# Compressed interaction network over gathered embeddings, followed by a top MLP

A Trainium2 kernel in raw Bass, and a series of changes to it. Each change is traced through the code, then its result is given.

The kernel processes eight batches of 128 rows in sixteen half-batch stages. GpSimd gathers embeddings, TensorE transposes them, and the result goes through `xT` in DRAM and back into `xk`, `xs` and `xr`. VectorE multiplies features by features, or by `h1` and `h2`, into the ring `z`; tiles of kind D or G are split into `zh` and `zl` by ScalarE with VectorE or GpSimd, and TensorE contracts every tile with the layer weights into `curA` or `curB`. ScalarE applies bias and relu in `take0`, `take1` and `take2`, VectorE sums into `zA` and `zB`, and a three-layer MLP ends the kernel. Ordering between engines comes from counting semaphores such as `z_ready`, `hi_ready`, `lo_dve`, `lo_pool`, `z_used` and `read0` to `read2`; a head of 27 tiles precedes the loop over pairs of 94 tiles.

## The inputs

The reference program's inputs, by name, type and shape:

~~~text
dense_ctx: float32 [1024, 16]
ids: int32 [1024, 39]
tbl_0: float32 [125000, 16]
tbl_1: float32 [1000, 16]
tbl_2: float32 [1250, 16]
tbl_3: float32 [12500, 16]
tbl_4: float32 [1000, 16]
tbl_5: float32 [12500, 16]
tbl_6: float32 [125000, 16]
tbl_7: float32 [1000, 16]
tbl_8: float32 [125000, 16]
tbl_9: float32 [125000, 16]
tbl_10: float32 [12500, 16]
tbl_11: float32 [12500, 16]
tbl_12: float32 [1000, 16]
tbl_13: float32 [125000, 16]
tbl_14: float32 [1250, 16]
tbl_15: float32 [1250, 16]
tbl_16: float32 [12500, 16]
tbl_17: float32 [125000, 16]
tbl_18: float32 [125000, 16]
tbl_19: float32 [1250, 16]
tbl_20: float32 [1000, 16]
tbl_21: float32 [12500, 16]
tbl_22: float32 [125000, 16]
tbl_23: float32 [1250, 16]
tbl_24: float32 [12500, 16]
tbl_25: float32 [125000, 16]
tbl_26: float32 [12500, 16]
tbl_27: float32 [1000, 16]
tbl_28: float32 [1000, 16]
tbl_29: float32 [125000, 16]
tbl_30: float32 [1250, 16]
tbl_31: float32 [12500, 16]
tbl_32: float32 [125000, 16]
tbl_33: float32 [1250, 16]
tbl_34: float32 [1250, 16]
tbl_35: float32 [12500, 16]
tbl_36: float32 [1250, 16]
tbl_37: float32 [1250, 16]
tbl_38: float32 [125000, 16]
W_top1: float32 [272, 512]
b_top1: float32 [512]
W_top2: float32 [512, 256]
b_top2: float32 [256]
W_top3: float32 [256, 1]
L0_rec_W0: float32 [1521, 128]
L0_rec_W1: float32 [2496, 128]
L0_rec_W2: float32 [2496, 128]
L0_rec_b0: float32 [128]
L0_rec_b1: float32 [128]
L0_rec_b2: float32 [128]
~~~

## The kernel

This version passes the check below.

~~~python
from contextlib import ExitStack
import concourse.bass as bass
from concourse import mybir
F32 = mybir.dt.float32
I32 = mybir.dt.int32
U32 = mybir.dt.uint32
ALU = mybir.AluOpType
ACT = mybir.ActivationFunctionType
AX = mybir.AxisListType
P = 128
B, F, D, L = 1024, 39, 16, 128
H = L // 2
NB = B // P
HD = D // 2
N = HD * P
BK = 512
NBK = N // BK
NST = 2 * NB
K = 3
SH = (F + 1) // 2
T0 = -(-SH // K)
R0 = K * F
XR = F + T0 * K - 1
T1 = -(-F // 2)
DN = 16
M1, M2 = 512, 256
F32R = mybir.dt.float32r
KINDS0 = "FDFGFDF"
KINDS1 = "GFDFGFGFDFGFGDFGFDGF"
KINDS = {0: KINDS0, 1: KINDS1, 2: KINDS1}
ROUND = T0 + 2 * T1
PAIR = 2 * ROUND
HEAD = T0 + T1
ROUND_KINDS = KINDS[0] + KINDS[2] + KINDS[1]
HEAD_KINDS = KINDS[0] + KINDS[1]
PAIR_KINDS = ROUND_KINDS + ROUND_KINDS
LAST_KINDS = ROUND_KINDS + KINDS[2]
RING = 5
SPLIT_RING = 4
XS_RING = 4
LAG_SUB = 2
LAG_READ = 3
def kind(kinds, i):
    return kinds[i] if i >= 0 else HEAD_KINDS[i + HEAD]
def splits(kinds, i, which="DG"):
    if i >= 0:
        return sum(k in which for k in kinds[:i + 1])
    return -sum(k in which for k in HEAD_KINDS[i + 1 + HEAD:])
def total(which, j):
    return sum(k in which for k in HEAD_KINDS) + j * sum(k in which for k in PAIR_KINDS)
def slot(i):
    return i % RING if i >= 0 else (PAIR + i) % RING
def split_slot(kinds, i):
    n = splits(kinds, i) - 1
    return n % SPLIT_RING if n >= 0 else (splits(PAIR_KINDS, PAIR - 1) + n) % SPLIT_RING
def before(i):
    m = i - 1
    while slot(m) != slot(i):
        m -= 1
    return m
def split_before(kinds, i):
    m = i - 1
    while m >= -HEAD and (kind(kinds, m) == "F" or split_slot(kinds, m) != split_slot(kinds, i)):
        m -= 1
    return m if m >= -HEAD else None
def start(j):
    return HEAD + PAIR * j
def rows1(t):
    return P if 2 * t + 1 < F else H
def which_tile(kinds, i):
    if i < 0:
        i += HEAD
        return (0, i) if i < T0 else (1, i - T0)
    if kinds is LAST_KINDS and i >= ROUND:
        return 2, i - ROUND
    i %= ROUND
    return (0, i) if i < T0 else (2, i - T0) if i < T0 + T1 else (1, i - T0 - T1)
def cin_tower(nc, dense, ids, tables, w_top1, b_top1, w_top2, b_top2, w_top3, w0, w1, w2, b0, b1, b2, out):
    xT = nc.dram_tensor("xT", [NB, 2, XR, N], F32, kind="Internal").ap()
    w0_cols = nc.dram_tensor("w0_cols", [F, XR, L], F32, kind="Internal").ap()
    w0_rows = nc.dram_tensor("w0_rows", [XR, F, L], F32, kind="Internal").ap()
    with ExitStack() as ctx:
        def sb(name, shape, dt=F32):
            return ctx.enter_context(nc.sbuf_tensor(name, shape, dt))
        def sem(name):
            return ctx.enter_context(nc.semaphore(name))
        curA, curB, h1, h2 = [ctx.enter_context(nc.psum_tensor(n, [P, N], F32)) for n in ("curA", "curB", "h1", "h2")]
        ident = sb("ident", [P, P])
        idx = sb("idx", [P, F], I32)
        emb = sb("emb", [P, F * D])
        xk = sb("xk", [R0, N])
        xs = sb("xs", [R0, XS_RING, N])
        xr = sb("xr", [P, T1, N])
        z = sb("z", [P, RING, N])
        zh = sb("zh", [P, SPLIT_RING, N], F32R)
        zl = sb("zl", [P, SPLIT_RING, N], F32R)
        direct = sb("direct", [P, N])
        last = sb("last", [P, N])
        xc = last[0:F, :]
        zA = sb("zA", [P, B])
        zB = sb("zB", [P, B])
        part = sb("part", [P, P])
        bias0 = sb("bias0", [P, 1])
        bias1 = sb("bias1", [P, 1])
        bias2 = sb("bias2", [P, 1])
        bt1 = sb("bt1", [P, M1 // P])
        bt2 = sb("bt2", [P, M2 // P])
        wt3 = sb("wt3", [P, M2 // P])
        wf = {n: sb(f"wf{n}", [P, KINDS[n].count("F"), L]) for n in KINDS}
        wh = {n: sb(f"wh{n}", [P, len(KINDS[n]) - KINDS[n].count("F"), L], F32R) for n in KINDS}
        wl = {n: sb(f"wl{n}", [P, len(KINDS[n]) - KINDS[n].count("F"), L], F32R) for n in KINDS}
        def full_at(n, t):
            return KINDS[n][:t].count("F")
        def split_at(n, t):
            return t - full_at(n, t)
        per = N // L
        stage = {0: xr[:, 0:1, :].rearrange("p a (t l) -> p (a t) l", l=L)[:, 0:T0, :],
                 1: xr[:, 2:2 + -(-T1 // per), :].rearrange("p a (t l) -> p (a t) l", l=L)[:, 0:T1, :],
                 2: xr[:, 5:5 + -(-T1 // per), :].rearrange("p a (t l) -> p (a t) l", l=L)[:, 0:T1, :]}
        w0t = xr[:, 1:2, :].rearrange("p a (t l) -> p (a t) l", l=L)[:, 0:T0, :]
        emb1 = zB[:, 0:F * D]
        hid1 = xr[:, 0:M1 // P, :]
        hid2 = xr[:, 4:4 + M2 // P, :]
        y = xr[0:1, 6, :]
        wA = xr[:, 7, 0:M1]
        wB = xr[:, 7, M1:2 * M1]
        wC = xr[0:DN, 8, 0:M1]
        wt2 = xr[:, 9, :].rearrange("p (k n) -> p k n", n=M2)
        zC = xr[0:DN, 10, :]
        dn = xr[:, 8, M1:M1 + NB * DN].rearrange("p (j c) -> p j c", c=DN)
        TOP_SLOTS = 11
        ident_zeroed = sem("ident_zeroed")
        ident_ready = sem("ident_ready")
        idx_loaded = sem("idx_loaded")
        gathered = sem("gathered")
        emb_copied = sem("emb_copied")
        small_loaded = sem("small_loaded")
        weights_loaded = sem("weights_loaded")
        w0_copied = sem("w0_copied")
        w0_zeroed = sem("w0_zeroed")
        w0_loaded = sem("w0_loaded")
        w0_summed = sem("w0_summed")
        w_hi = sem("w_hi")
        w_lo = sem("w_lo")
        transposed = sem("transposed")
        xc_copied = sem("xc_copied")
        xT_written = [sem(f"xT_written{h}") for h in range(2)]
        xk_loaded = sem("xk_loaded")
        xs_loaded = [sem(f"xs_loaded{r}") for r in range(XS_RING)]
        xr_loaded = [sem(f"xr_loaded{q}") for q in range(T1 // 2)]
        z_ready = sem("z_ready")
        hi_ready = sem("hi_ready")
        lo_dve = sem("lo_dve")
        lo_pool = sem("lo_pool")
        z_used = sem("z_used")
        read0 = sem("read0")
        read1 = sem("read1")
        read2 = sem("read2")
        sum_done = sem("sum_done")
        add_done = sem("add_done")
        top_loaded = sem("top_loaded")
        dense_loaded = sem("dense_loaded")
        dense_turned = sem("dense_turned")
        dense_copied = sem("dense_copied")
        top_done = sem("top_done")
        top_read = sem("top_read")
        out_written = sem("out_written")
        block = ctx.enter_context(nc.Block())
        @block.gpsimd
        def _(pool):
            def load_ids(b):
                pool.dma_start(idx[:, :], ids[bass.ds(b * P, P), :]).then_inc(idx_loaded, 16)
            def gather(f, to):
                nc.gpsimd.indirect_dma_start(
                    out=to[:, f * D:(f + 1) * D], out_offset=None, in_=tables[f],
                    in_offset=bass.IndirectOffsetOnAxis(ap=idx[:, f:f + 1].bitcast(U32), axis=0),
                ).then_inc(gathered, 16)
            def subtract(kinds, j, i):
                if kind(kinds, i) == "G":
                    n, t = which_tile(kinds, i)
                    r = R0 if n == 0 else rows1(t)
                    q = split_slot(kinds, i)
                    pool.wait_ge(hi_ready, total("DG", j) + splits(kinds, i))
                    nc.gpsimd.tensor_tensor(zl[0:r, q, :], z[0:r, slot(i), :], zh[0:r, q, :],
                                            ALU.subtract).then_inc(lo_pool, 1)
            load_ids(0)
            nc.gpsimd.memset(ident[:], 1.0).then_inc(ident_zeroed, 1)
            pool.wait_ge(idx_loaded, 16)
            for f in range(F):
                gather(f, emb)
            pool.wait_ge(ident_zeroed, 1)
            nc.gpsimd.affine_select(out=ident[:], in_=ident[:], compare_op=ALU.is_equal, fill=0.0, base=0,
                                    pattern=[[-1, P]], channel_multiplier=1).then_inc(ident_ready, 1)
            pool.wait_ge(gathered, 16 * F)
            load_ids(1)
            pool.wait_ge(idx_loaded, 32)
            f = 0
            while f < F - HEAD:
                gather(f, emb1)
                f += 1
            for i in range(-HEAD, 0):
                gather(f, emb1)
                f += 1
                subtract(PAIR_KINDS, 0, i)
            def turn(kinds, j, gathers):
                f = 0
                first, lead = 22, 4
                step = (PAIR - 1 - first - lead) / F
                for i in range(len(kinds)):
                    subtract(kinds, j, i)
                    if gathers and i == first:
                        pool.wait_ge(gathered, 16 * F * (j + 2))
                        pool.wait_ge(transposed, 4 * (j + 2))
                        load_ids(j + 2)
                    if gathers and i == first + lead:
                        pool.wait_ge(idx_loaded, 16 * (j + 3))
                        pool.nop(nofuse=True)
                    while gathers and f < F and i >= first + lead + f * step:
                        gather(f, emb)
                        f += 1
                assert not gathers or f == F
            with pool.Fori(0, NB - 2) as j:
                turn(PAIR_KINDS, j, True)
            turn(PAIR_KINDS, NB - 2, False)
            turn(LAST_KINDS, NB - 1, False)
        @block.sync
        def _(sp):
            w0v = w0.rearrange("(f g) l -> f g l", f=F)
            sp.dma_start(w0_cols[:, 0:F, :], w0v).then_inc(w0_copied, 16)
            sp.dma_start(w0_cols[:, F:XR, :], w0v[:, 0:XR - F, :]).then_inc(w0_copied, 16)
            sp.dma_start(w0_rows[0:F, :, :], w0v).then_inc(w0_copied, 16)
            sp.dma_start(w0_rows[F:XR, :, :], w0v[0:XR - F, :, :]).then_inc(w0_copied, 16)
            full = P * (T1 - 1)
            for w, n, cols in ((w1, 1, ((0, H, H), (H, 0, H))), (w2, 2, ((0, 0, L),))):
                for to, fr, m in cols:
                    sp.dma_start(stage[n][:, 0:T1 - 1, to:to + m],
                                 w[0:full, fr:fr + m].rearrange("(t p) l -> p t l", p=P)).then_inc(weights_loaded, 16)
                    sp.dma_start(stage[n][0:H, T1 - 1, to:to + m],
                                 w[full:full + H, fr:fr + m]).then_inc(weights_loaded, 16)
            with nc.allow_non_contiguous_dma(reason="a few small columns"):
                sp.dma_start(bias0[:, :], b0.rearrange("(l o) -> l o", o=1)).then_inc(small_loaded, 16)
                b1v = b1.rearrange("(l o) -> l o", o=1)
                sp.dma_start(bias1[0:H, :], b1v[H:L, :]).then_inc(small_loaded, 16)
                sp.dma_start(bias1[H:L, :], b1v[0:H, :]).then_inc(small_loaded, 16)
                sp.dma_start(bias2[:, :], b2.rearrange("(l o) -> l o", o=1)).then_inc(small_loaded, 16)
                sp.dma_start(bt1[:, :], b_top1.rearrange("(m p) -> p m", p=P)).then_inc(small_loaded, 16)
                sp.dma_start(bt2[:, :], b_top2.rearrange("(m p) -> p m", p=P)).then_inc(small_loaded, 16)
                sp.dma_start(wt3[:, :], w_top3.rearrange("(m p) o -> p (m o)", p=P)).then_inc(small_loaded, 16)
            sp.wait_ge(w0_copied, 64)
            sp.wait_ge(w0_zeroed, 1)
            for t in range(T0):
                for k in range(K):
                    s = K * t + k
                    if s < SH:
                        cols = bass.AP(w0_cols.tensor, s * L, [[(XR + 1) * L, F], [1, L]])
                        sp.dma_start(stage[0][k:R0:K, t, :], cols).then_inc(w0_loaded, 16)
                    if 0 < s < SH:
                        rows = bass.AP(w0_rows.tensor, s * F * L, [[(F + 1) * L, F], [1, L]])
                        sp.dma_start(w0t[k:R0:K, t, :], rows).then_inc(w0_loaded, 16)
            def load_xk(b, half):
                for k in range(K):
                    src = bass.AP(xT.tensor, (2 * b + half) * XR * N, [[N, F], [1, N]])
                    sp.dma_start(xk[k:R0:K, :], src).then_inc(xk_loaded, 16)
            def load_xs(t, b, half):
                for k in range(K):
                    src = bass.AP(xT.tensor, ((2 * b + half) * XR + K * t + k) * N, [[N, F], [1, N]])
                    sp.dma_start(xs[k:R0:K, t % XS_RING, :], src).then_inc(xs_loaded[t % XS_RING], 16)
            def load_xr(q, b, half):
                for par in range(2):
                    n = 2 if 4 * q + 2 + par < F else 1
                    src = bass.AP(xT.tensor, ((2 * b + half) * XR + 4 * q + par) * N, [[0, H], [2 * N, n], [1, N]])
                    sp.dma_start(xr[par * H:par * H + H, 2 * q:2 * q + n, :], src).then_inc(xr_loaded[q], 16)
            def first_xs(b, half):
                load_xk(b, half)
                for t in range(XS_RING):
                    load_xs(t, b, half)
            def round_loads(s, j, i, b, half, b2, half2):
                for t in range(XS_RING, T0):
                    sp.wait_ge(z_ready, start(j) + i + t - XS_RING + 1)
                    load_xs(t, b, half)
                for q in range(T1 // 2):
                    sp.wait_ge(z_ready, start(j) + i + T0 + 2 * q + 2)
                    load_xr(q, b, half)
                if b2 is not None:
                    sp.wait_ge(xT_written[half2], 32 * (b2 + 1))
                    first_xs(b2, half2)
            sp.wait_ge(xT_written[0], 32)
            first_xs(0, 0)
            sp.wait_ge(w_lo, sum(len(k) - k.count("F") for k in KINDS.values()))
            sp.wait_ge(w_hi, sum(len(k) for k in KINDS.values()))
            for t in range(XS_RING, T0):
                sp.wait_ge(z_ready, t - XS_RING + 1)
                load_xs(t, 0, 0)
                load_xr(t - XS_RING, 0, 0)
            for q in range(T0 - XS_RING, T1 // 2):
                load_xr(q, 0, 0)
            sp.wait_ge(z_ready, T0)
            sp.wait_ge(xT_written[1], 32)
            first_xs(0, 1)
            with sp.Fori(0, NB - 1) as j:
                round_loads(2 * j, j, 0, j, 1, j + 1, 0)
                round_loads(2 * j + 1, j, ROUND, j + 1, 0, j + 1, 1)
            round_loads(NST - 2, NB - 1, 0, NB - 1, 1, None, None)
            sp.wait_ge(z_ready, start(NB - 1) + ROUND + 9)
            sp.dma_start(dn, dense.rearrange("(j p) c -> p j c", p=P)).then_inc(dense_loaded, 16)
            sp.wait_ge(z_ready, start(NB - 1) + ROUND + TOP_SLOTS)
            sp.dma_start(wA[0:H, :], w_top1[H:2 * H, :]).then_inc(top_loaded, 16)
            sp.dma_start(wA[H:P, :], w_top1[0:H, :]).then_inc(top_loaded, 16)
            sp.dma_start(wB[:, :], w_top1[P:2 * P, :]).then_inc(top_loaded, 16)
            sp.dma_start(wC[:, :], w_top1[2 * P:2 * P + DN, :]).then_inc(top_loaded, 16)
            sp.dma_start(wt2[:, :, :], w_top2.rearrange("(k p) n -> p k n", p=P)).then_inc(top_loaded, 16)
            sp.wait_ge(top_read, 14)
            sp.dma_start(out.rearrange("b o -> o b"), y).then_inc(out_written, 16)
            sp.wait_ge(out_written, 16)
        @block.vector
        def _(dve):
            nc.vector.memset(xr[:, 0:2, :], 0.0).then_inc(w0_zeroed, 1)
            def weight_lo(n, t, m):
                dve.wait_ge(w_hi, m + 1)
                dst, q = wl[n], split_at(n, t)
                nc.vector.tensor_tensor(dst[:, q, :], stage[n][:, t, :], wh[n][:, q, :], ALU.subtract).then_inc(w_lo, 1)
            dve.wait_ge(w0_loaded, 16 * (2 * SH - 1))
            nc.vector.tensor_tensor(stage[0], stage[0], w0t, ALU.add).then_inc(w0_summed, 1)
            m = 0
            for n in (1, 2, 0):
                for t in range(len(KINDS[n])):
                    if KINDS[n][t] != "F":
                        weight_lo(n, t, m)
                    m += 1
            def product(kinds, j, i, s):
                n, t = which_tile(kinds, i)
                m = before(i)
                if m >= -HEAD and kind(kinds, m) == "G":
                    dve.wait_ge(lo_pool, total("G", j) + splits(kinds, m, "G"))
                if m >= -HEAD and kind(kinds, m) == "D":
                    dve.wait_ge(lo_dve, total("D", j) + splits(kinds, m, "D"))
                if m >= -HEAD and kind(kinds, m) == "F":
                    dve.wait_ge(z_used, start(j) + m + 1)
                if n == 0:
                    if t == 0:
                        dve.wait_ge(xk_loaded, 16 * K * (s + 1))
                    r, loads = t % XS_RING, len(range(t % XS_RING, T0, XS_RING))
                    dve.wait_ge(xs_loaded[r], 16 * K * (loads * s + t // XS_RING + 1))
                    nc.vector.tensor_tensor(z[0:R0, slot(i), :], xk[:, :], xs[:, r, :], ALU.mult).then_inc(z_ready, 1)
                else:
                    if t == 0 and n == 1:
                        dve.wait_ge(read0, 3 * (s + 1))
                    if t == 0 and n == 2:
                        dve.wait_ge(read1, 3 * (s + 1))
                    if t % 2 == 0 and n == 1:
                        dve.wait_ge(xr_loaded[t // 2], 32 * (s + 1))
                    r, h = rows1(t), h1 if n == 1 else h2
                    nc.vector.tensor_tensor(z[0:r, slot(i), :], xr[0:r, t, :], h[0:r, :], ALU.mult).then_inc(z_ready, 1)
            def subtract(kinds, j, i):
                if i >= -HEAD and kind(kinds, i) == "D":
                    n, t = which_tile(kinds, i)
                    r = R0 if n == 0 else rows1(t)
                    q = split_slot(kinds, i)
                    dve.wait_ge(hi_ready, total("DG", j) + splits(kinds, i))
                    nc.vector.tensor_tensor(zl[0:r, q, :], z[0:r, slot(i), :], zh[0:r, q, :],
                                            ALU.subtract).then_inc(lo_dve, 1)
            def sum_d(src, s, half, b, which, total_):
                dst = total_[:, bass.ds(b * P, P)]
                if half and which == 1:
                    dve.wait_ge(add_done, 2 * b + 1)
                nc.vector.tensor_reduce(part[:] if half else dst, src[:].rearrange("p (d b) -> p b d", d=HD),
                                        AX.X, ALU.add).then_inc(sum_done, 1)
                if half:
                    dve.wait_ge(sum_done, 2 * s + 1 + which)
                    nc.vector.tensor_tensor(dst, dst, part[:], ALU.add).then_inc(add_done, 1)
            def round_(kinds, s, j, i0, b, half):
                for u in range(ROUND):
                    i = i0 + u
                    if u == T0:
                        dve.wait_ge(read1, 3 * (s + 1))
                        sum_d(direct, s, half, b, 0, zA)
                    if u == T0 + T1 + 8:
                        dve.wait_ge(read2, s + 1)
                        sum_d(last, s, half, b, 1, zB)
                    product(kinds, j, i, s if T0 <= u < T0 + T1 else s + 1)
                    subtract(kinds, j, i - LAG_SUB)
            for i in range(-HEAD, -T1):
                product(PAIR_KINDS, 0, i, 0)
                subtract(PAIR_KINDS, 0, i - LAG_SUB)
            for i in range(-T1 - LAG_SUB, -T1):
                subtract(PAIR_KINDS, 0, i)
            for i in range(-T1, 0):
                product(PAIR_KINDS, 0, i, 0)
                if i - LAG_SUB >= -T1:
                    subtract(PAIR_KINDS, 0, i - LAG_SUB)
            with dve.Fori(0, NB - 1) as j:
                round_(PAIR_KINDS, 2 * j, j, 0, j, 0)
                round_(PAIR_KINDS, 2 * j + 1, j, ROUND, j, 1)
            round_(LAST_KINDS, NST - 2, NB - 1, 0, NB - 1, 0)
            for i in range(ROUND - LAG_SUB, ROUND):
                subtract(LAST_KINDS, NB - 1, i)
            for i in range(ROUND, ROUND + T1 + LAG_SUB):
                if i < ROUND + T1:
                    product(LAST_KINDS, NB - 1, i, NST - 1)
                if i - LAG_SUB >= ROUND:
                    subtract(LAST_KINDS, NB - 1, i - LAG_SUB)
            dve.wait_ge(read1, 3 * NST)
            sum_d(direct, NST - 1, 1, NB - 1, 0, zA)
            dve.wait_ge(read2, NST)
            sum_d(last, NST - 1, 1, NB - 1, 1, zB)
        @block.scalar
        def _(act):
            def weight_hi(n, t):
                if KINDS[n][t] == "F":
                    dst = wf[n][:, full_at(n, t), :]
                else:
                    dst = wh[n][:, split_at(n, t), :]
                r = P if n == 0 else rows1(t)
                nc.scalar.activation(dst[0:r, :], stage[n][0:r, t, :], ACT.Copy).then_inc(w_hi, 1)
            act.wait_ge(weights_loaded, 16 * 6)
            for n in (1, 2, 0):
                if n == 0:
                    act.wait_ge(w0_summed, 1)
                for t in range(len(KINDS[n])):
                    weight_hi(n, t)
            def hi(kinds, j, i):
                if kind(kinds, i) != "F":
                    n, t = which_tile(kinds, i)
                    r = R0 if n == 0 else rows1(t)
                    act.wait_ge(z_ready, start(j) + i + 1)
                    m = split_before(kinds, i)
                    if m is not None:
                        act.wait_ge(z_used, start(j) + m + 1)
                    nc.scalar.activation(zh[0:r, split_slot(kinds, i), :], z[0:r, slot(i), :],
                                         ACT.Copy).then_inc(hi_ready, 1)
            def copy_xc(b, half, cur):
                if half == 1:
                    act.wait_ge(xT_written[0], 32 * (b + 1))
                elif b is not 0:
                    act.wait_ge(xT_written[1], 32 * b)
                for r in range(2):
                    act.wait_ge(transposed, 4 * b + 2 * half + r + 1)
                    nc.scalar.activation(xc[:, r * BK:(r + 1) * BK], cur[0:F, r * BK:(r + 1) * BK],
                                         ACT.Copy).then_inc(xc_copied, 1)
                act.wait_ge(xc_copied, 4 * b + 2 * half + 2)
                to = xT[bass.ds(b, 1), half, :, :].rearrange("o f c -> (o f) c")
                act.dma_start(to[0:F, :], xc[:, :]).then_inc(xT_written[half], 16)
                act.dma_start(to[F:XR, :], xc[0:XR - F, :]).then_inc(xT_written[half], 16)
            def relu(dst, src, bias, done):
                nc.scalar.activation(dst, src, ACT.Relu, bias=bias).then_inc(done, 1)
            def take0(s, cur):
                relu(h1[0:H, :], cur[0:H, :], bias0[0:H, :], read0)
                relu(h1[H:P, :], cur[0:H, :], bias0[0:H, :], read0)
                if s is not 0:
                    act.wait_ge(sum_done, 2 * s - 1)
                relu(direct[H:P, :], cur[H:P, :], bias0[H:P, :], read0)
            def take1(cur):
                relu(h2[0:H, :], cur[H:P, :], bias1[H:P, :], read1)
                relu(h2[H:P, :], cur[H:P, :], bias1[H:P, :], read1)
                relu(direct[0:H, :], cur[0:H, :], bias1[0:H, :], read1)
            def take2(cur, b=None):
                if b is not None:
                    act.wait_ge(xT_written[1], 32 * (b + 1))
                relu(last[:, :], cur[:, :], bias2[:, :], read2)
            copy_xc(0, 0, curA)
            copy_xc(0, 1, curB)
            act.wait_ge(small_loaded, 16 * 7)
            for i in range(-HEAD, 0):
                hi(PAIR_KINDS, 0, i)
                if i == -T1 - 1:
                    act.wait_ge(z_used, T0)
                    take0(0, curA)
            act.wait_ge(gathered, 2 * 16 * F)
            act.wait_ge(transposed, 4)
            nc.scalar.activation(emb[:, :], emb1, ACT.Copy).then_inc(emb_copied, 1)
            def round_(kinds, s, j, i0, cur, other, b_next):
                for u in range(ROUND):
                    i = i0 + u
                    hi(kinds, j, i)
                    if u == LAG_READ - 1:
                        act.wait_ge(z_used, start(j) + i0)
                        take1(other)
                    if u == T0 - 1 + LAG_READ:
                        act.wait_ge(z_used, start(j) + i0 + T0)
                        take0(s + 1, cur)
                    if b_next is not None and u in (T0 + 7, T0 + 13):
                        copy_xc(b_next, int(u == T0 + 13), cur)
                    if u == T0 + T1 - 1 + LAG_READ:
                        act.wait_ge(z_used, start(j) + i0 + T0 + T1)
                        take2(other, b_next)
            with act.Fori(0, NB - 1) as j:
                round_(PAIR_KINDS, 2 * j, j, 0, curA, curB, j + 1)
                round_(PAIR_KINDS, 2 * j + 1, j, ROUND, curB, curA, None)
            j = NB - 1
            round_(LAST_KINDS, NST - 2, j, 0, curA, curB, None)
            act.wait_ge(z_used, start(j) + ROUND)
            take1(curA)
            for i in range(ROUND, ROUND + T1):
                hi(LAST_KINDS, j, i)
                if i == ROUND + 18:
                    act.wait_ge(dense_turned, 1)
                    nc.scalar.activation(zC, h1[0:DN, :], ACT.Copy).then_inc(dense_copied, 1)
            act.wait_ge(z_used, start(j) + ROUND + T1)
            take2(curB)
            ps = (h1, curA, h2, curB)
            g = 0
            for n in range(NBK):
                for m in range(M1 // P):
                    act.wait_ge(top_done, g + 1)
                    relu(hid1[:, m, n * BK:(n + 1) * BK], ps[g // 2][:, (g % 2) * BK:(g % 2 + 1) * BK],
                         bt1[:, m:m + 1], top_read)
                    g += 1
            for n in range(NBK):
                for m in range(M2 // P):
                    act.wait_ge(top_done, g + 1)
                    relu(hid2[:, m, n * BK:(n + 1) * BK], ps[(g % 8) // 2][:, (g % 2) * BK:(g % 2 + 1) * BK],
                         bt2[:, m:m + 1], top_read)
                    g += 1
            for n in range(NBK):
                act.wait_ge(top_done, g + 1)
                nc.scalar.activation(y[:, n * BK:(n + 1) * BK], ps[(g % 8) // 2][0:1, (g % 2) * BK:(g % 2 + 1) * BK],
                                     ACT.Copy).then_inc(top_read, 1)
                g += 1
        @block.tensor
        def _(pe):
            def transposes(half, cur):
                ev = emb[:, :].rearrange("p (f d) -> p f d", d=D)
                for r in range(2):
                    for c in range(4):
                        mm = nc.tensor.transpose(cur[0:F, r * BK + c * P:r * BK + (c + 1) * P],
                                                 ev[:, :, HD * half + 4 * r + c], ident[:, :])
                    mm.then_inc(transposed, 1)
            def contract(kinds, j, i, cur, tiles):
                n, t = which_tile(kinds, i)
                r = R0 if n == 0 else rows1(t)
                first, stop = t == 0, t == tiles - 1
                def passes(w, v, start_, stop_):
                    for b in range(NBK):
                        mm = nc.tensor.matmul(cur[:, b * BK:(b + 1) * BK], w[0:r, :], v[0:r, b * BK:(b + 1) * BK],
                                              start=start_, stop=stop_)
                    return mm
                if kind(kinds, i) == "F":
                    pe.wait_ge(z_ready, start(j) + i + 1)
                    mm = passes(wf[n][:, full_at(n, t), :], z[:, slot(i), :], first, stop)
                else:
                    q, w = split_slot(kinds, i), split_at(n, t)
                    pe.wait_ge(hi_ready, total("DG", j) + splits(kinds, i))
                    passes(wl[n][:, w, :], zh[:, q, :], first, False)
                    passes(wh[n][:, w, :], zh[:, q, :], False, False)
                    lo = lo_dve if kind(kinds, i) == "D" else lo_pool
                    pe.wait_ge(lo, total(kind(kinds, i), j) + splits(kinds, i, kind(kinds, i)))
                    mm = passes(wh[n][:, w, :], zl[:, q, :], False, stop)
                mm.then_inc(z_used, 1)
            pe.wait_ge(ident_ready, 1)
            pe.wait_ge(gathered, 16 * F)
            transposes(0, curA)
            transposes(1, curB)
            pe.wait_ge(w_hi, sum(len(k) for k in KINDS.values()))
            pe.wait_ge(w_lo, sum(len(k) - k.count("F") for k in KINDS.values()))
            pe.wait_ge(xc_copied, 4)
            for i in range(-HEAD, 0):
                if i < -T1:
                    contract(PAIR_KINDS, 0, i, curA, T0)
                else:
                    contract(PAIR_KINDS, 0, i, curB, T1)
            def round_(kinds, s, j, i0, cur, other, b_next):
                if s is not 0:
                    pe.wait_ge(read2, s)
                for u in range(T0):
                    contract(kinds, j, i0 + u, cur, T0)
                pe.wait_ge(read1, 3 * (s + 1))
                for u in range(T0, T0 + T1):
                    contract(kinds, j, i0 + u, other, T1)
                    if b_next is not None and u == T0 + 4:
                        pe.wait_ge(read0, 3 * (s + 2))
                        pe.wait_ge(emb_copied, 1)
                        pe.wait_ge(gathered, 16 * F * (b_next + 1))
                        pe.nop(nofuse=True)
                        transposes(0, cur)
                    if b_next is not None and u == T0 + 10:
                        pe.wait_ge(xc_copied, 4 * b_next + 2)
                        pe.nop(nofuse=True)
                        transposes(1, cur)
                pe.wait_ge(read0, 3 * (s + 2))
                if b_next is not None:
                    pe.wait_ge(xc_copied, 4 * b_next + 4)
                for u in range(T0 + T1, ROUND):
                    contract(kinds, j, i0 + u, cur, T1)
            with pe.Fori(0, NB - 1) as j:
                round_(PAIR_KINDS, 2 * j, j, 0, curA, curB, j + 1)
                round_(PAIR_KINDS, 2 * j + 1, j, ROUND, curB, curA, None)
            j = NB - 1
            round_(LAST_KINDS, NST - 2, j, 0, curA, curB, None)
            pe.wait_ge(read2, NST - 1)
            for i in range(ROUND, ROUND + T1):
                contract(LAST_KINDS, j, i, curB, T1)
                if i == ROUND + 16:
                    pe.wait_ge(dense_loaded, 16)
                    for c in range(NB):
                        mm = nc.tensor.transpose(h1[0:DN, c * P:(c + 1) * P], dn[:, c, :], ident[:, :])
                    mm.then_inc(dense_turned, 1)
            ps = (h1, curA, h2, curB)
            def bank(g):
                return ps[(g % 8) // 2][:, (g % 2) * BK:(g % 2 + 1) * BK]
            pe.wait_ge(top_loaded, 16 * 5)
            pe.wait_ge(dense_copied, 1)
            pe.wait_ge(read1, 3 * NST)
            pe.wait_ge(add_done, 2 * NB - 2)
            g = 0
            for n in range(NBK):
                if n == 1:
                    pe.wait_ge(read2, NST)
                    pe.wait_ge(add_done, 2 * NB)
                for m in range(M1 // P):
                    parts = ((wA, zA), (wB, zB), (wC, zC))
                    for q, (w, v) in enumerate(parts):
                        mm = nc.tensor.matmul(bank(g), w[:, m * P:(m + 1) * P], v[:, n * BK:(n + 1) * BK],
                                              start=(q == 0), stop=(q == len(parts) - 1))
                    mm.then_inc(top_done, 1)
                    g += 1
            for n in range(NBK):
                pe.wait_ge(top_read, (n + 1) * (M1 // P))
                for m in range(M2 // P):
                    if g - 8 >= (n + 1) * (M1 // P):
                        pe.wait_ge(top_read, g - 7)
                    for q in range(M1 // P):
                        mm = nc.tensor.matmul(bank(g), wt2[:, q, m * P:(m + 1) * P], hid1[:, q, n * BK:(n + 1) * BK],
                                              start=(q == 0), stop=(q == M1 // P - 1))
                    mm.then_inc(top_done, 1)
                    g += 1
            for n in range(NBK):
                pe.wait_ge(top_read, NBK * M1 // P + (n + 1) * (M2 // P))
                for q in range(M2 // P):
                    mm = nc.tensor.matmul(bank(g)[0:1, :], wt3[:, q:q + 1], hid2[:, q, n * BK:(n + 1) * BK],
                                          start=(q == 0), stop=(q == M2 // P - 1))
                mm.then_inc(top_done, 1)
                g += 1
_TBL = [f"tbl_{f}" for f in range(F)]
_INS = (["dense_ctx", "ids"] + _TBL + ["W_top1", "b_top1", "W_top2", "b_top2", "W_top3"]
        + ["L0_rec_W0", "L0_rec_W1", "L0_rec_W2", "L0_rec_b0", "L0_rec_b1", "L0_rec_b2"])
def kernel(**inputs):
    import numpy as _np
    import concourse.bacc as _bacc
    from concourse import mybir as _mybir
    from concourse.bass_utils import run_bass_kernel_spmd as _run
    nc = _bacc.Bacc("TRN2", target_bir_lowering=False, num_devices=1)
    arrays, aps = {}, {}
    for name in _INS:
        a = _np.ascontiguousarray(inputs[name])
        arrays[f"in_{name}_dram"] = a
        aps[name] = nc.dram_tensor(f"in_{name}_dram", a.shape, _mybir.dt.from_np(a.dtype), kind="ExternalInput").ap()
    out = nc.dram_tensor("out_0_dram", (B, 1), F32, kind="ExternalOutput").ap()
    args = [aps["dense_ctx"], aps["ids"], [aps[n] for n in _TBL]] + [aps[n] for n in _INS[2 + F:]]
    cin_tower(nc, *args, out)
    r = _run(nc, [arrays], core_ids=[0])
    return r.results[0]["out_0_dram"]
~~~

## The check

Each version is built for the chip and then run in the instruction-level simulator with its race detector on. The run must end, and the outputs must be finite and agree with the reference within bounds. A version can fail by a data race (a PSUM bank conflict among them), a semaphore race, a deadlock, NaN or inf, wrong values, a read of memory that it has not written, or a refusal by the build. The simulator fills memory that was never written with NaN and refuses most reads of bytes that still belong to an earlier tile.

## Change 1, to the kernel above

~~~diff
--- before.py
+++ after.py
@@ -204,18 +204,17 @@
                 subtract(PAIR_KINDS, 0, i)
             def turn(kinds, j, gathers):
                 f = 0
-                first, lead = 22, 4
-                step = (PAIR - 1 - first - lead) / F
+                first, step = 22, (PAIR - 26) / F
                 for i in range(len(kinds)):
                     subtract(kinds, j, i)
                     if gathers and i == first:
                         pool.wait_ge(gathered, 16 * F * (j + 2))
                         pool.wait_ge(transposed, 4 * (j + 2))
                         load_ids(j + 2)
-                    if gathers and i == first + lead:
+                    if gathers and i == first + 1:
                         pool.wait_ge(idx_loaded, 16 * (j + 3))
                         pool.nop(nofuse=True)
-                    while gathers and f < F and i >= first + lead + f * step:
+                    while gathers and f < F and i >= first + 1 + f * step:
                         gather(f, emb)
                         f += 1
                 assert not gathers or f == F
@@ -246,6 +245,7 @@
                 sp.dma_start(bt1[:, :], b_top1.rearrange("(m p) -> p m", p=P)).then_inc(small_loaded, 16)
                 sp.dma_start(bt2[:, :], b_top2.rearrange("(m p) -> p m", p=P)).then_inc(small_loaded, 16)
                 sp.dma_start(wt3[:, :], w_top3.rearrange("(m p) o -> p (m o)", p=P)).then_inc(small_loaded, 16)
+                sp.dma_start(dn[:, :, :], dense.rearrange("(j p) c -> p j c", p=P)).then_inc(small_loaded, 16)
             sp.wait_ge(w0_copied, 64)
             sp.wait_ge(w0_zeroed, 1)
             for t in range(T0):
~~~

The change starts each pair's gathers one tile after load_ids instead of four, respaces them, and adds an early load of dense into dn counted on small_loaded. Two things are to be checked: whether act.wait_ge(small_loaded, 16 * 7) guarantees that every bias column has landed before relu reads it, and whether the early write of dn is ordered against load_xr's writes to the same bytes of xr.

Seven DMAs counted on `small_loaded` fill `bias0`, `bias1` (two), `bias2`, `bt1`, `bt2` and `wt3`, which makes 112. The load of `dn` is an eighth on the same semaphore, so the total is 128, while ScalarE still waits `act.wait_ge(small_loaded, 16 * 7)`. SP issues all eight with no wait between them. The Trainium skill's page on DMA says that the engines of a transfer finish independently and that transfers in flight on one semaphore can fill each other's count. Thus 112 can consist of `dn`'s sixteen and six others, with a bias column still missing. The wait proves nothing about any one column, on a chip as well.

`dn` is `xr[:, 8, 512:640]`, and `load_xr(4)` writes slots 8 and 9 of `xr`. SP issues it after `z_ready` reaches 3, with no wait on `small_loaded`, so the two writes are unordered: a second fault. After `xT_written[0]` reaches 32, that load stands behind twelve load calls and three products, whereas ScalarE meets its ambiguous wait straight after `copy_xc(0, 1, curB)`.

Verdict: it fails with a semaphore race.

Result: the version failed with a semaphore race.

~~~text
SemaphoreRace: Activation (I-2421) waits for semaphore $105 small_loaded >= 112, which can be met by SP (I-693) (incremented it to 16), SP (I-694) (incremented it to 32), SP (I-695) (incremented it to 48), SP (I-696) (incremented it to 64), SP (I-697) (incremented it to 80), SP (I-698) (incremented it to 96), SP (I-699) (incremented it to 112) and also by SP (I-694) (incremented it to 32), SP (I-695) (incremented it to 48), SP (I-696) (incremented it to 64), SP (I-697) (incremented it to 80), SP (I-698) (incremented it to 96), SP (I-699) (incremented it to 112), SP (I-700) (incremented it to 128): on hardware the wait may pass after either.
~~~

## Change 2, to the kernel above

~~~diff
--- before.py
+++ after.py
@@ -25,8 +25,8 @@
 DN = 16
 M1, M2 = 512, 256
 F32R = mybir.dt.float32r
-KINDS0 = "FDFGFDF"
-KINDS1 = "GFDFGFGFDFGFGDFGFDGF"
+KINDS0 = "FDFFDFF"
+KINDS1 = "".join("G" if t % 2 == 0 else "D" if t % 6 == 3 else "F" for t in range(T1))
 KINDS = {0: KINDS0, 1: KINDS1, 2: KINDS1}
 ROUND = T0 + 2 * T1
 PAIR = 2 * ROUND
@@ -35,9 +35,9 @@
 HEAD_KINDS = KINDS[0] + KINDS[1]
 PAIR_KINDS = ROUND_KINDS + ROUND_KINDS
 LAST_KINDS = ROUND_KINDS + KINDS[2]
-RING = 5
-SPLIT_RING = 4
-XS_RING = 4
+RING = 4
+SPLIT_RING = 3
+XS_RING = 3
 LAG_SUB = 2
 LAG_READ = 3
 def kind(kinds, i):
@@ -428,10 +428,10 @@
                         act.wait_ge(z_used, start(j) + m + 1)
                     nc.scalar.activation(zh[0:r, split_slot(kinds, i), :], z[0:r, slot(i), :],
                                          ACT.Copy).then_inc(hi_ready, 1)
-            def copy_xc(b, half, cur):
+            def copy_xc(b, half, cur, first=False):
                 if half == 1:
                     act.wait_ge(xT_written[0], 32 * (b + 1))
-                elif b is not 0:
+                elif not first:
                     act.wait_ge(xT_written[1], 32 * b)
                 for r in range(2):
                     act.wait_ge(transposed, 4 * b + 2 * half + r + 1)
@@ -443,10 +443,10 @@
                 act.dma_start(to[F:XR, :], xc[0:XR - F, :]).then_inc(xT_written[half], 16)
             def relu(dst, src, bias, done):
                 nc.scalar.activation(dst, src, ACT.Relu, bias=bias).then_inc(done, 1)
-            def take0(s, cur):
+            def take0(s, cur, first=False):
                 relu(h1[0:H, :], cur[0:H, :], bias0[0:H, :], read0)
                 relu(h1[H:P, :], cur[0:H, :], bias0[0:H, :], read0)
-                if s is not 0:
+                if not first:
                     act.wait_ge(sum_done, 2 * s - 1)
                 relu(direct[H:P, :], cur[H:P, :], bias0[H:P, :], read0)
             def take1(cur):
@@ -457,14 +457,14 @@
                 if b is not None:
                     act.wait_ge(xT_written[1], 32 * (b + 1))
                 relu(last[:, :], cur[:, :], bias2[:, :], read2)
-            copy_xc(0, 0, curA)
+            copy_xc(0, 0, curA, first=True)
             copy_xc(0, 1, curB)
             act.wait_ge(small_loaded, 16 * 7)
             for i in range(-HEAD, 0):
                 hi(PAIR_KINDS, 0, i)
                 if i == -T1 - 1:
                     act.wait_ge(z_used, T0)
-                    take0(0, curA)
+                    take0(0, curA, first=True)
             act.wait_ge(gathered, 2 * 16 * F)
             act.wait_ge(transposed, 4)
             nc.scalar.activation(emb[:, :], emb1, ACT.Copy).then_inc(emb_copied, 1)
@@ -559,8 +559,6 @@
                 else:
                     contract(PAIR_KINDS, 0, i, curB, T1)
             def round_(kinds, s, j, i0, cur, other, b_next):
-                if s is not 0:
-                    pe.wait_ge(read2, s)
                 for u in range(T0):
                     contract(kinds, j, i0 + u, cur, T0)
                 pe.wait_ge(read1, 3 * (s + 1))
~~~

The change sets new tile kinds, shortens the z, zh/zl and xs rings, replaces the "is not 0" tests with a first flag, and drops the tensor engine's per-round read2 wait. Two things are to be checked: whether take2 finishes reading its accumulator before the next round's first matmul overwrites it, and whether product, at the pair wrap, waits only for subtractions or matmuls that can already complete.

In round s, `take2(other, b_next)` reads its accumulator at u = 29 and raises `read2` to s + 1. The next round's first `contract` overwrites that accumulator. Its tile is F in `"FDFFDFF"`, so it waits `pe.wait_ge(z_ready, start(j) + i + 1)`, raised by VectorE's product of that tile. VectorE passed `dve.wait_ge(read2, s + 1)` at u = 35 of the round before, ahead of that product, so the read is over. Round 0 follows a head without any `take2`.

94 % 4 = 2, so tiles -2 and -1 hold z slots 0 and 1, and tiles 0 and 1 reuse them only two tiles later. `subtract(kinds, j, i - LAG_SUB)` stands behind product i, so a D two tiles back would be awaited before its own subtraction. Tile -2 is `KINDS1[18]`, G: product 0 waits `lo_pool`, which GpSimd raises after tile -2's `hi`; that `hi` waits for product -2 and for `z_used` of tile -6. Tile -1 is F: product 1 waits `z_used` from a contract of an earlier product. Tiles 2 and 3 reuse slots of tiles -4 and -3, six back; inside a pair the distance is four.

Verdict: it passes the check.

Result: the version passed the check.

## Change 3, on top of change 2

~~~diff
--- before.py
+++ after.py
@@ -25,8 +25,8 @@
 DN = 16
 M1, M2 = 512, 256
 F32R = mybir.dt.float32r
-KINDS0 = "FDFFDFF"
-KINDS1 = "".join("G" if t % 2 == 0 else "D" if t % 6 == 3 else "F" for t in range(T1))
+KINDS0 = "FDFGFDF"
+KINDS1 = "GFDFGFGFDFGFGDFGFDGF"
 KINDS = {0: KINDS0, 1: KINDS1, 2: KINDS1}
 ROUND = T0 + 2 * T1
 PAIR = 2 * ROUND
@@ -35,9 +35,9 @@
 HEAD_KINDS = KINDS[0] + KINDS[1]
 PAIR_KINDS = ROUND_KINDS + ROUND_KINDS
 LAST_KINDS = ROUND_KINDS + KINDS[2]
-RING = 4
-SPLIT_RING = 3
-XS_RING = 3
+RING = 5
+SPLIT_RING = 4
+XS_RING = 4
 LAG_SUB = 2
 LAG_READ = 3
 def kind(kinds, i):
~~~

The change restores the kernel's original tile kinds and ring lengths while keeping the first flag and the absence of the tensor engine's per-round read2 wait. Two things are to be checked: whether every z, zh and zl slot is released before its reuse where the pair wraps, and whether the z_ready wait of a round's first contract implies that take2 has finished reading that accumulator.

94 % 5 = 4, so tiles -4 to -1 hold z slots 0 to 3 and tile -5 holds slot 4. Tiles 0 to 4 take these over from kinds F, D, G, F and G, and `product` waits `z_used`, `lo_dve`, `lo_pool`, `z_used` and `lo_pool` in turn. The subtraction of D tile -3 ran behind product -1, ahead of product 1. Since a subtraction first waits `hi_ready`, its count covers both readers of `z`.

A pair holds 50 split tiles. Tiles -3, -2, -7 and -5 own split slots 0, 1, 2 and 3, and tiles 1, 3, 5 and 7 reuse them. `hi` waits `z_used` of exactly those owners, after all their passes, and the writer of `zl` waits on that `hi`.

A round's first tile is F, so its `contract` waits for a `z_ready` raised by VectorE's product. VectorE had passed `dve.wait_ge(read2, s + 1)` at u = 35 of the preceding round, and `read2` is raised by `take2` itself. The overwriting matmul therefore follows the read.

Verdict: it passes the check.

Result: the version passed the check.

## Change 4, on top of change 3

~~~diff
--- before.py
+++ after.py
@@ -199,23 +199,23 @@
                 gather(f, emb1)
                 f += 1
             for i in range(-HEAD, 0):
-                gather(f, emb1)
-                f += 1
+                if i >= -T1:
+                    gather(f, emb1)
+                    f += 1
                 subtract(PAIR_KINDS, 0, i)
             def turn(kinds, j, gathers):
                 f = 0
-                first, lead = 22, 4
-                step = (PAIR - 1 - first - lead) / F
+                first, step = 22, (PAIR - 26) / F
                 for i in range(len(kinds)):
                     subtract(kinds, j, i)
                     if gathers and i == first:
                         pool.wait_ge(gathered, 16 * F * (j + 2))
                         pool.wait_ge(transposed, 4 * (j + 2))
                         load_ids(j + 2)
-                    if gathers and i == first + lead:
+                    if gathers and i == first + 1:
                         pool.wait_ge(idx_loaded, 16 * (j + 3))
                         pool.nop(nofuse=True)
-                    while gathers and f < F and i >= first + lead + f * step:
+                    while gathers and f < F and i >= first + 1 + f * step:
                         gather(f, emb)
                         f += 1
                 assert not gathers or f == F
~~~

The change issues the head loop's emb1 gathers only where `i >= -T1`, and in each pair starts the emb gathers one tile after load_ids with wider spacing. Two things are to be checked: whether each gather into emb follows both the arrival of its idx and the transposes that read the old emb, and whether both schedules issue exactly F gathers, keeping every gathered threshold right.

In `turn`, GpSimd waits `pool.wait_ge(transposed, 4 * (j + 2))` at i = 22 and only then calls `load_ids(j + 2)`. At i = 23 it waits `idx_loaded`, and the first gather into `emb` stands behind that wait. The step is 68 / 39, so f = 38 falls due at 89.3 and goes out at i = 90: all 39 are issued, in the right order.

The head differs. `while f < F - HEAD:` still issues 39 - 27 = 12, and `if i >= -T1:` admits 20 more, so 32 of the 39 gathers exist. With the first batch, `gathered` stops at 71 * 16 = 1136. After the head's 14 `hi` copies, ScalarE parks at `act.wait_ge(gathered, 2 * 16 * F)`, which asks 1248.

GpSimd enters `turn` and reaches tile 3, G in `KINDS0`. Its `subtract` needs `hi_ready` 14 + 2 = 16, but the `hi` calls of tiles 1 and 3 stand behind ScalarE's wait. The next gathers come only from i = 23, behind this subtraction. Each engine waits for the other, and TensorE starves at tile 1.

Verdict: it deadlocks.

Result: the version deadlocked.

~~~text
DeadlockException: Deadlock detected!
simulate(): machine quiescent with 15 timeline(s) still parked — deadlock:
  Core 0: ACT waits for PL, PL waits for ACT.
  The program has branches, so an instruction said to be still to come may never run.
  Core 0: ACT is stuck at I-2442 (EventSemaphore, just before kernel.py:470): gathered (Sem103) is 1136 and must be >= 1248. PL I-347 (DMACopy, kernel.py:174) would add 16, but comes 20 instructions after I-299, where PL is stuck; 38 more instructions would add to it.
  Core 0: PL is stuck at I-299 (TensorTensor, kernel.py:184): hi_ready (Sem133) is 14 and must be >= 16. ACT I-2457 (Activation, kernel.py:429) would add 1, but comes 6 instructions after I-2442, where ACT is stuck; 85 more instructions would add to it.
  Core 0: PE is stuck at I-3156 (Matmult, kernel.py:534): hi_ready (Sem133) is 14 and 
~~~
